# A change to a kernel

A Trainium2 kernel in raw Bass. Each change is traced through the code before it is run; then its result is given, and at the end why.

## The inputs

The reference program's inputs, by name, type and shape:

~~~text
L0_attn_x: float32 [2, 1024, 256]
L0_attn_Wq: float32 [256, 256]
L0_attn_Wk: float32 [256, 256]
L0_attn_Wv: float32 [256, 256]
L0_attn_Wo: float32 [256, 256]
L0_ffn_w_gate_up: float32 [2048, 256]
L0_ffn_w_down: float32 [256, 1024]
L1_attn_Wq: float32 [2048, 256]
L1_attn_Wk: float32 [512, 256]
L1_attn_Wv: float32 [512, 256]
L1_attn_Wo: float32 [256, 2048]
L1_attn_Wkc: float32 [32, 128]
L1_attn_Wgslc: float32 [16, 256]
L1_attn_Wgswa: float32 [16, 256]
L1_ffn_w_gate: float32 [1024, 256]
L1_ffn_w_up: float32 [1024, 256]
L1_ffn_w_down: float32 [256, 1024]
L2_attn_W_in: float32 [256, 4640]
L2_attn_b_in: float32 [4640]
L2_attn_conv_w: float32 [2560, 4]
L2_attn_conv_b: float32 [2560]
L2_attn_A_log: float32 [32]
L2_attn_D_param: float32 [32]
L2_attn_dt_bias: float32 [32]
L2_attn_norm_w: float32 [2048]
L2_attn_W_out: float32 [2048, 256]
L2_attn_b_out: float32 [256]
L2_attn_mup_vector: float32 [4640]
L2_ffn_w1: float32 [704, 256]
L2_ffn_w2: float32 [704, 256]
L2_ffn_w3: float32 [256, 704]
L3_attn_Ws: float32 [256, 32]
L3_attn_Wa: float32 [256, 32]
L3_attn_Wo: float32 [256, 256]
L3_attn_bo: float32 [256]
L3_ffn_router_w: float32 [256, 16]
L3_ffn_W1: float32 [16, 256, 512]
L3_ffn_W2: float32 [16, 512, 256]
~~~

## The kernel

This version passes the check below. Parts that the changes do not touch are left out, as marked.

~~~python
import numpy as np
from contextlib import ExitStack
import concourse.bass as bass
from concourse import mybir
F32 = mybir.dt.float32
U32 = mybir.dt.uint32
I32 = mybir.dt.int32
F32R = mybir.dt.float32r
ALU = mybir.AluOpType
ACT = mybir.ActivationFunctionType
AX = mybir.AxisListType
T = 2048
NT = 16
D = 256
NEG = -1.0e30
X0, XNT0, CONST0, WA0, WF0, WK0, EX0, END = 0, 4096, 8192, 9216, 22224, 28672, 52000, 53200
EW0 = END - 14 * 2048
R0 = END - 24832
# ... lines 19 to 21 left out
        self.sem, self.base = sem, base
class Waits:
    def __init__(self, engine):
        self.engine, self.had = engine, {}
    def wait_ge(self, signal, n):
        n = n + signal.base if n > 0 else 0
        if n > self.had.get(signal.sem.name, 0):
            self.had[signal.sem.name] = n
            self.engine.wait_ge(signal.sem, n)
class Slots:
    def __init__(self, n):
        self.n, self.at, self.freed = n, -1, [None] * n
    def take(self, name, count):
        self.at = (self.at + 1) % self.n
        before, self.freed[self.at] = self.freed[self.at], (name, count)
# ... lines 37 to 47 left out
        self.n, self.at = 0, {}
    def add(self, *key):
        self.n += 1
        self.at[key] = self.n
class Net:
    def __init__(self, nc, ctx, ins, outs):
        self.nc, self.ctx, self.ins, self.outs = nc, ctx, ins, outs
        with nc.sbuf_tensor("whole", [128, END], F32) as self.whole:
            pass
        self.front = ctx.enter_context(nc.sbuf_tensor("front", [128, R0], F32))
        with nc.sbuf_tensor("back", [128, END - R0], F32) as self.back:
            pass
        self.rounded = ctx.enter_context(nc.sbuf_tensor("rounded", [128, END - R0], F32R))
        self.PS = ctx.enter_context(nc.psum_tensor("ps", [128, 8, 512], F32))
# ... lines 62 to 64 left out
        self.xg = nc.dram_tensor("xg", (SLOTS * 128, 258), F32, kind="Internal").ap()
# ... lines 66 to 68 left out
        self.ident = self.sb(CONST0, 128)
        self.mask = self.sb(CONST0 + 128, 128)
        self.ones = self.sb(CONST0 + 256, 128)
# ... lines 72 to 90 left out
    def sbr(self, at, *shape):
        return self.view(self.rounded, at - R0, shape)
    def sbw(self, at, *shape):
        return self.view(self.whole, at, shape)
    def sb(self, at, *shape):
        if at >= R0:
            return self.view(self.back, at - R0, shape)
        return self.view(self.front, at, shape)
# ... lines 99 to 128 left out
        self.net = net
# ... lines 130 to 150 left out
        self.net, self.arrived, self.groups = net, arrived, groups
# ... lines 152 to 156 left out
    def __init__(self, net, name, pairs, more=0):
        self.net, self.pairs, self.after = net, pairs, []
# ... lines 159 to 165 left out
class Norm(Stage):
    def __init__(self, net, XN=None, work=WK0, x=None, inside=False, last=6):
        self.net, self.XN, self.x, self.inside, self.last = net, XN, x, inside, last
        self.st = net.sb(work, 16, 6)
# ... lines 170 to 174 left out
        self.add = net.flag("n_eps", 4 if inside else 0)
# ... lines 176 to 183 left out
        at = (self.last if g == 3 else 6) if self.inside else 2 * (g % 2)
# ... lines 185 to 203 left out
    def dve_stats(self, e, w, g):
        X, four = self.net.X, slice(4 * g, 4 * g + 4)
# ... lines 206 to 231 left out
class Ffn(Stage):
    def __init__(self, net, Wgu, Wd, load, norm, work=WK0, side=None, leave=True):
        self.net, self.Wgu, self.Wd, self.load, self.norm, self.side = net, Wgu, Wd, load, norm, side
        self.tmp = [net.sb(work + 512 * i, 512) for i in range(3)]
        self.H = [net.sb(work + 1536 + 4096 * i, 8, 512) for i in range(2)]
# ... lines 237 to 254 left out
    def pe(self, e, w):
        PS, XNT = self.net.PS, self.net.XNT
        w.wait_ge(self.load.arrived, self.load.total)
        for step in self.order.steps:
            n = self.order.no[step]
            if step[0] == "up":
                _, tt, f = step
                tok = slice(tt * 512, tt * 512 + 512)
# ... lines 263 to 287 left out
        for step in self.order.steps:
# ... lines 289 to 295 left out
    def dve(self, e, w):
        X, PS = self.net.X, self.net.PS
        for step in self.order.steps:
# ... lines 299 to 324 left out
        self.net, self.h = net, heads
# ... lines 326 to 335 left out
        net, h = self.net, self.h
# ... lines 337 to 346 left out
class Heads0(Stage):
    def __init__(self, net):
        self.net = net
        sb, sbr = net.sb, net.sbr
# ... lines 351 to 362 left out
        self.low = [sb(WF0 + 4096 + 1024 * i, 1024) for i in range(2)]
        self.nm = [sb(net.misc + 32 * i, 2, 4, 4) for i in range(2)]
        at = WK0
        self.QS = net.view(net.rounded, at - R0, (8, 1024)).rearrange("p (s h) t -> p s h t", s=2)
        self.KS = net.view(net.rounded, at + 8192 - R0, (8, 1024)).rearrange("p (s h) t -> p s h t", s=2)
        self.high = [sbr(at + 16384 + 1024 * i, 1024) for i in range(2)]
# ... lines 369 to 386 left out
        self.pn, self.an, self.dn, self.gn = [{s: i + 1 for i, s in enumerate(s for s in o if s[0] not in self.OWN)}
                                              for o in self.orders]
        ring = Slots(3)
        self.slot = {}
        for step in p:
# ... lines 392 to 397 left out
        self.products = net.flag("a_products", len(self.pn))
        self.activations = net.flag("a_activations", len(self.an))
        self.results = net.flag("a_dve_results", len(self.dn))
        self.pooled = net.flag("a_pool_results", len(self.gn))
# ... lines 402 to 490 left out
        i, before = self.slot[key]
# ... lines 492 to 497 left out
    def bank(self, key):
        return self.net.PS[:, 5 + self.slot[key][0], :]
# ... lines 500 to 511 left out
    def pe(self, e, w):
        net, PS, XNT, P = self.net, self.net.PS, self.net.XNT, self.products
        for step in self.orders[0]:
# ... lines 515 to 517 left out
            elif kind == "proj":
# ... lines 519 to 523 left out
                tok = slice(k // 2 * 1024 + tt * 512, k // 2 * 1024 + tt * 512 + 512)
# ... lines 525 to 529 left out
            elif kind == "v":
# ... lines 531 to 534 left out
                tok = slice(b * 1024 + i * 128, b * 1024 + i * 128 + 128)
# ... lines 536 to 615 left out
    def act(self, e, w):
        PS, A = self.net.PS, self.activations
        for step in self.orders[1]:
# ... lines 619 to 672 left out
    def dve(self, e, w):
        D, X = self.results, self.net.X
        for step in self.orders[2]:
# ... lines 676 to 758 left out
        G = self.pooled
        for step in self.orders[3]:
# ... lines 761 to 788 left out
    def rows(self, z, h, x, o):
# ... lines 790 to 834 left out
class Heads1(Stage):
    def __init__(self, net):
        self.net = net
        sb = net.sb
# ... lines 839 to 848 left out
        self.G = sb(WK0 + 13312, 16, 16)
        self.sg = sb(WK0 + 13568, 512)
        work = WK0 + 13568
        self.P = [sb(work + 4096 * i, 4, 1024) for i in range(2)]
        self.PT = [sb(work + 8192 + 512 * i, 512) for i in range(3)]
        self.st = [sb(net.misc + 32 * i, 4, 8) for i in range(2)]
# ... lines 855 to 865 left out
        self.ffn, self.Wd, self.before = ffn, Wd, before
        self.units = [(G, qt) for G in range(8) for qt in range(8)]
        p, a, d, g = self.orders = [self.order(k) for k in ("pe", "act", "dve", "pool")]
        self.pn, self.an, self.dn, self.gn = [{s: i + 1 for i, s in enumerate(s for s in o if s[0] not in self.OWN)}
                                              for o in self.orders]
        ring = Slots(3)
        self.slot = {}
        for step in p:
# ... lines 874 to 885 left out
        self.products = net.flag("b_products", len(self.pn))
        self.activations = net.flag("b_activations", len(self.an))
        self.results = net.flag("b_dve_results", len(self.dn))
        self.pooled = net.flag("b_pool_results", len(self.gn))
# ... lines 890 to 925 left out
        for n, (G, qt) in enumerate(self.units):
# ... lines 927 to 947 left out
        for G in range(8):
# ... lines 949 to 969 left out
    def bank(self, key):
        return self.net.PS[:, 4 + self.slot[key][0], :]
    def take(self, w, key):
        before = self.slot[key][1]
# ... lines 974 to 989 left out
    def pe(self, e, w):
        net, PS, XNT, P = self.net, self.net.PS, self.net.XNT, self.products
# ... lines 992 to 995 left out
        for step in self.orders[0]:
# ... lines 997 to 1013 left out
            elif kind == "v":
# ... lines 1015 to 1018 left out
                tok = slice(b * 1024 + i * 128, b * 1024 + i * 128 + 128)
# ... lines 1020 to 1022 left out
            elif kind == "proj":
                _, G, tt, h = step
                b, g = G // 4, G % 4
                tok = slice(b * 1024 + tt * 512, b * 1024 + tt * 512 + 512)
                c = (g * 4 + h) * 128
                o = self.take(w, step)
                for k in range(2):
                    W = self.Wk[:, k, g * 128:g * 128 + 128] if h < 0 else self.Wq[:, k, c:c + 128]
# ... lines 1031 to 1070 left out
    def act(self, e, w):
        PS, A = self.net.PS, self.activations
        for step in self.orders[1]:
# ... lines 1074 to 1109 left out
    def dve(self, e, w):
        X, D = self.net.X, self.results
        for step in self.orders[2]:
# ... lines 1113 to 1177 left out
    def pool(self, e, w):
        S = self.pooled
        for step in self.orders[3]:
# ... lines 1181 to 1188 left out
            elif kind == "rope":
# ... lines 1190 to 1192 left out
                e.tensor_scalar(dst, dst, self.scale, 1.0, ALU.mult, ALU.mult).then_inc(S.sem, 1)
            elif kind == "end":
# ... lines 1195 to 1197 left out
                e.tensor_scalar(self.P[n % 2][:, h, :nk], self.P[n % 2][:, h, :nk], self.st[n % 2][:, 3, h:h + 1], 1.0,
                                ALU.mult, ALU.mult).then_inc(S.sem, 1)
# ... lines 1200 to 1202 left out
class Clear(Stage):
    def __init__(self, net):
        self.net = net
# ... lines 1206 to 1214 left out
    def sp(self, e, w):
        xg = self.net.xg
        w.wait_ge(self.blank, 3)
        for c in range(2):
            e.dma_start(xg[:, 128 * c:128 * c + 128].rearrange("(a p) c -> p a c", p=128),
                        self.zero.unsqueeze(1).broadcast_to([128, SLOTS, 128])).then_inc(self.done.sem, 16)
        e.dma_start(xg[:, 256:258].rearrange("(a p) c -> p a c", p=128), self.spare).then_inc(self.done.sem, 16)
class Mamba(Stage):
    def __init__(self, net):
        self.net = net
        sb, m = net.sb, net.misc
# ... lines 1226 to 1233 stand in the diff
        self.mup, self.bin, self.cw, self.cb, self.Dv, self.nw = (v[:, 0:36], v[:, 36:72], v[:, 72:152], v[:, 152:172],
                                                                  v[:, 172:188], v[:, 188:204])
        self.bm = sb(m + 204, 36)
        self.dv = sb(m + 240, 4, 32)
        self.bout = sb(WK0 + 21520, 256)
        self.BC = sb(WK0, 4, 1024)
        self.BT = sb(WK0 + 4096, 8, 256)
        self.RAW = sb(WK0 + 6144, 2, 1032)
        self.XC = [sb(WA0 + 13376, 2, 1024), sb(WK0 + 8208, 2, 1024)]
        self.sq = [sb(WA0 + 16960 + 512 * i, 512) for i in range(2)]
        self.rs = [sb(EX0 + 1024 + 8 * i, 8) for i in range(2)]
# ... lines 1245 to 1259 stand in the diff
        self.late = Load(net, "w_attn_out", [(self.Wout, "l2_wout")])
class MambaSteps:
    def __init__(self, net, mem):
        self.net, self.m = net, mem
# ... lines 1264 to 1267 left out
        self.lin = s("d_lin", 4)
        self.exp = s("d_exp", 2)
        self.chain = s("d_chain", 15)
# ... lines 1271 to 1282 stand in the diff
        w.wait_ge(m.load.arrived, m.load.total)
        for k in range(2):
            for j in range(4):
# ... lines 1286 to 1289 left out
        for i in range(4):
            t = e.transpose(net.PS[:, 7, i * 128:i * 128 + 128], self.wide[:, i * 128:i * 128 + 128], net.ident)
        t.then_inc(self.back.sem, 1)
    def pe_piece(self, e, w, n):
        net, j = self.net, n - 14
# ... lines 1295 to 1301 stand in the diff
    def act_begin(self, e, w):
        w.wait_ge(self.mm, 1)
        e.activation(self.wide, self.net.PS[:, 6, :], ACT.Copy).then_inc(self.held.sem, 1)
    def act_piece(self, e, w, n):
# ... lines 1306 to 1309 left out
            e.activation(m.dv[:, 3, :], m.dv[:, 3, :], ACT.Exp).then_inc(self.exp.sem, 1)
        elif n == 13:
            w.wait_ge(self.a_in, 1)
# ... lines 1313 to 1321 stand in the diff
                e.activation(m.Wout[:, k, :], m.Wout[:, k, :], ACT.Copy, scale=m.nw[:, k:k + 1])
    def dve_begin(self, e, w):
        net, m, W, c = self.net, self.m, self.W, self.lin
        wide = lambda r: m.dv[:, r:r + 1, :].broadcast_to([128, 16, 32])
# ... lines 1326 to 1338 left out
    def dve_piece(self, e, w, n):
        net, m, W, R, c = self.net, self.m, self.W, self.rows, self.chain
# ... lines 1341 to 1366 left out
            w.wait_ge(self.exp, 2)
            e.tensor_tensor(W[1], m.dt, wide(3), ALU.mult).then_inc(self.a_in.sem, 1)
# ... lines 1369 to 1407 stand in the diff
            "dve": {"stats": (17.0, 18.0, 32.6, 33.6), "rows": (32.0, 32.1, 33.2, 34.0)},
            "pool": {"root": (17.5, 18.5, 32.7, 33.7)}}
    def __init__(self, net, mem, norm, clear):
        self.net, self.m, self.norm, self.clear = net, mem, norm, clear
# ... lines 1412 to 1418 left out
        self.orders = {"pe": p, "act": a, "dve": d, "pool": g}
        self.raws = [s[1:3] for s in p if s[0] == "raw" and s[3] == 0]
        self.raw = {r: i for i, r in enumerate(self.raws)}
        beside = [k for kinds in self.NORM.values() for k in kinds]
        self.pn, self.an, self.dn, self.gn = [{s: i + 1 for i, s in enumerate(s for s in o if s[0] not in beside)}
                                              for o in (p, a, d, g)]
        ring_a, ring_b = Slots(2), Slots(3)
        self.slot = {}
        for step in p:
# ... lines 1428 to 1433 left out
        self.products = net.flag("m_products", len(self.pn))
        self.activations = net.flag("m_activations", len(self.an))
        self.results = net.flag("m_dve_results", len(self.dn))
        self.pooled = net.flag("m_pool_results", len(self.gn))
        self.crep = [net.flag("m_crep%d" % i, 64 * 16) for i in range(2)]
        self.blank = net.flag("m_blank", 1)
    A, B, S, Y = (0, 1), (2, 3, 4), 7, (5, 6)
    def order(self, engine):
        at, steps = self.AT[engine], []
# ... lines 1443 to 1468 left out
    @staticmethod
    def where(n):
# ... lines 1471 to 1484 stand in the diff
    def taps(self, b, i):
        m = self.m
        return m.BC[:, i - 16, :] if i > 15 else m.XC[(i // 2) % 2][:, i % 2, :]
    def take(self, w, key, banks):
        i, before = self.slot[key]
# ... lines 1490 to 1496 left out
    def bank(self, key, banks):
        return self.net.PS[:, banks[self.slot[key][0]], :]
# ... lines 1499 to 1509 stand in the diff
                p = self.take(w, step, self.A)
                tok = slice(b * 1024 + tt * 512, b * 1024 + tt * 512 + 512)
                for k in range(2):
                    t = e.matmul(p, m.Win[:, k, col:col + 128], XNT[:, k, tok], start=(k == 0), stop=(k == 1))
                t.then_inc(P.sem, 1)
            elif kind == "bt":
                _, q, r = step
                p = self.take(w, step, self.B)
                w.wait_ge(self.activations, self.an["silu", q // 2, 16 + q % 2])
                for c in range(4):
                    t = e.transpose(p[:, c * 128:c * 128 + 128],
# ... lines 1521 to 1530 stand in the diff
                w.wait_ge(self.activations, self.an["silu", b, 2 * g + 1])
                for i in range(4):
                    c = c4 * 512 + (2 * step[2] + i // 2) * 128
                    t = e.transpose(p[:, i * 128:i * 128 + 128], m.XC[g % 2][:, i % 2, c:c + 128], ident)
# ... lines 1535 to 1551 stand in the diff
                p = self.take(w, step, self.A)
                for k in range(2):
                    t = e.matmul(p, m.Win[:, k, col:col + 128], XNT[:, k, tok], start=(k == 0), stop=(k == 1))
                t.then_inc(P.sem, 1)
            elif kind == "st":
                w.wait_ge(self.results, self.dn["bd", n])
# ... lines 1558 to 1598 stand in the diff
                        t = e.matmul(net.PS[r, self.Y[h // 2], v], H[q, :], m.CP[q, o], start=False, stop=True,
                                     skip_group_check=True)
                t.then_inc(P.sem, 1)
            elif kind == "var":
                p = self.take(w, step, self.A)
                w.wait_ge(self.pooled, self.gn["square", n])
# ... lines 1605 to 1608 left out
            elif kind == "out":
                p = self.take(w, step, self.A)
                w.wait_ge(self.pooled, self.gn["gate", n, 0])
                w.wait_ge(self.pooled, self.gn["gate", n, 1])
                for j in range(2):
                    c = c4 * 512 + (2 * step[2] + j) * 128
                    for k in range(2):
                        t = e.matmul(p[:, j * 256:j * 256 + 256], m.Y[:, k, c:c + 128], m.Wout[:, 2 * g + k, :],
                                     start=(k == 0), stop=(k == 1))
# ... lines 1618 to 1624 stand in the diff
        for step in self.orders["act"]:
            kind, n = step[:2]
            if kind == "raw":
# ... lines 1628 to 1633 left out
                e.activation(m.RAW[:, r % 2, 3 + tt * 512:3 + tt * 512 + 512], self.bank(step, self.A),
                             ACT.Identity, scale=m.mup[:, tile:tile + 1],
                             bias=m.bm[:, tile:tile + 1]).then_inc(A.sem, 1)
            elif kind == "silu":
# ... lines 1638 to 1640 left out
                e.activation(dst, dst, ACT.Silu, bias=m.cb[:, i:i + 1]).then_inc(A.sem, 1)
            elif kind == "bt":
                _, q, r = step
                w.wait_ge(self.products, self.pn[step])
                if q > 1:
                    w.wait_ge(self.results, self.dn["bd", 8 * q - 9])
                e.activation(m.BT[:, 4 * r:4 * r + 4, q % 2 * 128:q % 2 * 128 + 128],
                             self.bank(step, self.B).rearrange("p (a b) -> p a b", a=4), ACT.Copy).then_inc(A.sem, 1)
            elif kind == "cb":
                w.wait_ge(self.products, self.pn[step])
# ... lines 1651 to 1657 stand in the diff
                w.wait_ge(self.products, self.pn[step])
                if n > 0:
                    w.wait_ge(self.pooled, self.gn["gate", n - 1, s])
                e.activation(m.Z[s], self.bank(step, self.A), ACT.Silu, scale=m.mup[:, tile:tile + 1],
                             bias=m.bm[:, tile:tile + 1]).then_inc(A.sem, 1)
            elif kind == "square":
                s = step[2]
                c4 = n % 2
                w.wait_ge(self.pooled, self.gn["gate", n, s])
                if n > 0:
                    w.wait_ge(self.products, self.pn["var", n - 1])
                    w.wait_ge(self.pooled, self.gn["square", n - 1])
                e.activation(m.sq[s], m.Y[:, s, c4 * 512:c4 * 512 + 512], ACT.Square).then_inc(A.sem, 1)
            elif kind == "mean":
                w.wait_ge(self.products, self.pn["var", n])
                if n > 1:
                    w.wait_ge(A, self.an["out", n - 2, 0])
                    w.wait_ge(A, self.an["out", n - 2, 1])
                e.activation(m.rs[n % 2], self.bank(("var", n), self.A)[:, 0:8], ACT.Identity, scale=1.0 / 256.0,
                             bias=net.eps).then_inc(A.sem, 1)
            elif kind == "out":
# ... lines 1679 to 1681 left out
                w.wait_ge(self.pooled, self.gn["mean", n])
                if n > 0:
                    w.wait_ge(self.pooled, self.gn["out", n - 1, r])
# ... lines 1685 to 1687 left out
                t.then_inc(A.sem, 1)
            elif kind == "xnt":
                self.wait_read(w)
# ... lines 1691 to 1697 stand in the diff
            half = slice(c4 * 512, c4 * 512 + 512)
            four = slice(c4 * 4, c4 * 4 + 4)
            if kind == "tap":
                _, b, i, k = step
                dst = self.taps(b, i)
                if k == 1:
                    w.wait_ge(self.pooled, self.gn["raw", b, i])
                else:
                    w.wait_ge(D, self.dn["tap", b, i, k - 1])
                e.scalar_tensor_tensor(dst, m.RAW[:, self.raw[b, i] % 2, k:k + 1024], m.cw[:, i * 4 + k:i * 4 + k + 1],
                                       dst, ALU.mult, ALU.add).then_inc(D.sem, 1)
            elif kind == "scan":
# ... lines 1710 to 1723 stand in the diff
                                    [128, 2, 4, 64]), ALU.mult).then_inc(D.sem, 1)
            elif kind == "cp":
                p = self.bank(step, self.B)
# ... lines 1727 to 1765 stand in the diff
                tile = 2 * g + s
                w.wait_ge(self.products, self.pn["across", n])
# ... lines 1768 to 1770 left out
                e.scalar_tensor_tensor(m.Y[:, s, half], m.XC[g % 2][:, s, half], m.Dv[:, tile:tile + 1],
                                       net.PS[:, self.Y[s], :], ALU.mult, ALU.add).then_inc(D.sem, 1)
            elif kind == "stats":
                half = (14, 15, 30, 31)[n]
                w.wait_ge(self.clear.done, 48)
                w.wait_ge(self.pooled, self.gn["out", half, 0])
                w.wait_ge(self.pooled, self.gn["out", half, 1])
# ... lines 1778 to 1781 left out
    def pool(self, e, w):
        net, m, G = self.net, self.m, self.pooled
        e.memset(m.RAW[:, :, 0:3], 0.0).then_inc(self.blank.sem, 1)
        for step in self.orders["pool"]:
            kind, n = step[:2]
            if kind == "raw":
                _, b, i = step
                w.wait_ge(self.blank, 1)
                w.wait_ge(self.activations, self.an["raw", b, i, 0])
                w.wait_ge(self.activations, self.an["raw", b, i, 1])
                if i > 15:
                    q = 2 * b + i % 2
                    if q > 1:
                        w.wait_ge(self.products, self.pn["cb", 8 * q - 9])
                        w.wait_ge(self.results, self.dn["cp", 8 * q - 9])
                else:
                    before = b * 8 + i // 2 - 2
                    if before >= 0:
                        w.wait_ge(self.results, self.dn["end", 2 * before + 1, i % 2])
                e.tensor_scalar(self.taps(b, i), m.RAW[:, self.raw[b, i] % 2, 0:1024], m.cw[:, i * 4:i * 4 + 1], 1.0,
                                ALU.mult, ALU.mult).then_inc(G.sem, 1)
            elif kind == "sel":
                u = n // 2
# ... lines 1805 to 1817 stand in the diff
                y = m.Y[:, s, n % 2 * 512:n % 2 * 512 + 512]
                w.wait_ge(self.results, self.dn["end", n, s])
                w.wait_ge(self.activations, self.an["gate", n, s])
                e.tensor_tensor(y, y, m.Z[s], ALU.mult).then_inc(G.sem, 1)
            elif kind == "square":
                w.wait_ge(self.activations, self.an["square", n, 0])
                w.wait_ge(self.activations, self.an["square", n, 1])
# ... lines 1825 to 1829 left out
            elif kind == "out":
                b, g, c4 = self.where(n)
                i = b * 8 + c4 * 4 + 2 * step[2]
                w.wait_ge(self.activations, self.an[step])
                if n > 1:
                    w.wait_ge(G, self.gn["out", n - 2, step[2]])
# ... lines 1836 to 1839 left out
    def sp(self, e, w):
        m = self.m
        for n in range(self.N):
            b, g, c4 = self.where(n)
# ... lines 1844 to 1846 left out
            if n > 1:
                w.wait_ge(self.results, self.dn["cp", n - 2])
# ... lines 1849 to 1851 left out
class Quantize:
    def __init__(self, net):
        self.net = net
# ... lines 1855 to 1861 left out
        self.st = net.sb(WA0 + 10816, 12)
# ... lines 1863 to 1867 left out
        self.low = net.flag("q_low", 3)
        self.high = net.flag("q_high", 3)
# ... lines 1870 to 1873 left out
    def dve_piece(self, e, w, n):
        st = self.st
# ... lines 1876 to 1886 left out
        elif n in (8, 16, 24):
            k = n // 8 - 1
            W, Q = self.all3[k]
# ... lines 1890 to 1895 left out
class Ternary(Stage):
    def __init__(self, net, mem, q, steps, before):
        self.net, self.m, self.q, self.steps, self.before = net, mem, q, steps, before
        at = R0 + 256
        self.XP = [net.sbr(at + 2048 * i, 2, 2, 512) for i in range(2)]
        self.H = [net.sbr(at + 4096 + 1024 * i, 2, 512) for i in range(9)]
        self.tmp = [net.sb(at + 13312 + 512 * i, 512) for i in range(3)]
        self.prod = [net.sb(at + 14848 + 512 * i, 512) for i in range(3)]
# ... lines 1904 to 1926 left out
    def rows(f):
        return 64 if f == 5 else 128
    def pe(self, e, w):
        PS, q, norm = self.net.PS, self.q, self.before.norm
        for step in self.order.steps:
# ... lines 1932 to 1967 left out
    def high(self, e, w, n):
# ... lines 1969 to 1974 left out
        for step in self.order.steps:
# ... lines 1976 to 1997 left out
    def dve(self, e, w):
        X, PS = self.net.X, self.net.PS
        for step in self.order.steps:
# ... lines 2001 to 2022 left out
        net = self.net
        for step in self.order.steps:
# ... lines 2025 to 2045 left out
        sb = net.sb
# ... lines 2047 to 2059 left out
        self.G = [sb(MW + 258 * i, 258) for i in range(3)] + [sb(P0 + 1024 + 258 * i, 258) for i in range(5)]
# ... lines 2061 to 2066 left out
    def __init__(self, net, first, last, signal=None):
        self.net, self.first, self.last = net, first, last
        self.arrived = signal or net.flag("w_experts", 32 * 16)
        self.after = []
# ... lines 2071 to 2079 left out
        self.net, self.first, self.arrived, self.router, self.attend = net, first, arrived, router, attend
# ... lines 2081 to 2089 left out
class Bias3(Stage):
    def __init__(self, net, mem):
        self.net, self.m = net, mem
        self.added = net.flag("b_added", 16)
    def pool(self, e, w):
        X = self.net.X
# ... lines 2096 to 2098 left out
class Router(Stage):
    def __init__(self, net, mem, clear):
        self.net, self.m, self.clear = net, mem, clear
        MW, sb = mem.MW, net.sb
# ... lines 2103 to 2106 left out
        self.both, self.S, self.before = (sb(MW + 1280 + 256 * i, 16, 16) for i in range(3))
# ... lines 2108 to 2161 left out
    def pe_count(self, e, w):
# ... lines 2163 to 2169 left out
        e.matmul(PS[:, 5, 256:272], net.ones, self.S[:, :, 15], start=True, stop=True,
                 skip_group_check=True).then_inc(self.cum.sem, 1)
# ... lines 2172 to 2295 left out
class Attend3(Stage):
    def __init__(self, net, mem, router, bias, experts, units):
        self.net, self.m, self.router, self.bias, self.units = net, mem, router, bias, units
        self.experts = experts
        N = len(units)
# ... lines 2301 to 2372 left out
    def end(self, i):
# ... lines 2374 to 2437 left out
    def act(self, e, w):
        PS, A = self.net.PS, self.activations
# ... lines 2440 to 2511 left out
class Experts(Stage):
    def __init__(self, net, mem, router, weights):
# ... lines 2514 to 2521 left out
        N = len(self.G)
# ... lines 2523 to 2529 left out
    def pe_turn(self, e, w, s):
        N = len(self.G)
# ... lines 2532 to 2610 left out
    def sp(self, e, w):
        xg, N, att = self.net.xg, len(self.G), self.attend
# ... lines 2613 to 2622 left out
class Combine(Stage):
# ... lines 2624 to 2629 left out
    def dve(self, e, w):
        X, Y = self.net.X, self.m.YT
# ... lines 2632 to 2652 left out
def stages(net):
# ... lines 2654 to 2678 left out
    scan = MambaScan(net, m, Norm(net, last.XN, CONST0 + 784, inside=True), clear)
# ... lines 2680 to 2788 left out
~~~

## The check

Each version is built for the chip and then run in the instruction-level simulator with its race detector on. The run must end, and the outputs must be finite and agree with the reference within bounds. A version can fail by a data race, a semaphore race, a deadlock, NaN or inf, wrong values, a read of memory that it has not written, or a refusal by the build. The simulator fills memory that was never written with NaN and refuses most reads of bytes that still belong to an earlier tile. The race detector takes semaphore waits and drains, with what follows from them, as order. Queue order serves between TensorE's matmuls and transposes, except in the row-tile case below; on another engine it does not order a compute instruction's write after an earlier compute instruction's read, whatever the distance. It also counts as data races, when nothing orders them, two engines on one PSUM bank and 32-partition quadrant, reads included; two matmuls from different row tiles of one tiling mode into one bank and quadrant; and two Pool instructions in which different Q7 cores both read or both write the same 16 partitions, the cores being counted from each operand's start partition. A wait on an engine's compute instruction covers its earlier compute instructions. Most reads of SBUF or PSUM bytes last written under another tensor's name are refused, padding included.

## Change 1, to the kernel above

~~~diff
--- before.py
+++ after.py
@@ -1226,8 +1226,7 @@
         self.Win = sb(WA0, 2, 4640)
         self.Wout = sb(WA0 + 9280, 16, 256)
         self.Crep = sb(WA0 + 15936, 1024)
-        self.sel = [net.sbr(R0 + 128 * i, 128) for i in range(2)]
-        self.ident4 = sb(EX0, 512)
+        self.ident8 = sb(EX0, 512)
         self.dt = sb(EX0 + 512, 16, 32)
         self.vec = sb(m, 204)
         v = self.vec
@@ -1245,15 +1244,18 @@
         self.mhalf = sb(EX0 + 1048, 8)
         self.pair = net.sbr(EX0 + 1056, 64)
         self.XD = sb(WK0 + 10256, 8, 256)
-        self.LT = sb(WK0 + 12304, 4, 8, 128)
+        self.LT = sb(WK0 + 12304, 2, 4, 256).rearrange("p c h (i t) -> p c h i t", i=4)
+        self.H = [sb(WK0 + 14352 + 64 * i, 64) for i in range(8)]
+        self.selA = [net.sbr(WK0 + 14864 + 512 * i, 4, 128) for i in range(2)]
+        self.selP = [net.sbr(WK0 + 15888 + 256 * i, 2, 128) for i in range(2)]
         self.Y = sb(WK0 + 16400, 2, 1024)
         self.CP = sb(WK0 + 18448, 1024)
-        self.R = net.sbr(WK0 + 19472, 2048)
+        self.Ra = net.sbr(WK0 + 19472, 1024)
+        self.Rp = net.sbr(WK0 + 20496, 1024)
         self.Z = [sb(WK0 + 21520 + 512 * i, 512) for i in range(2)]
         self.Bd = sb(WK0 + 22544, 4, 4, 32)
-        self.H = [sb(WK0 + 23056 + 64 * i, 64) for i in range(4)]
-        self.ach = sb(m + 368, 8)
-        self.CB = sb(WA0 + 15424, 512)
+        self.ach = sb(WK0 + 23056, 16)
+        self.CB = sb(WA0 + 15424, 256)
         self.O = [sb(WA0 + 17984 + 512 * i, 512) for i in range(2)]
         self.load = Load(net, "w_attn", [(self.Win, "l2_win"), (self.vec, "l2_vec"),
                                          (self.dv, "l2_dt"), (self.bout, "l2_bout")])
@@ -1271,12 +1273,12 @@
         self.a_in = s("d_a_in", 1)
         self.a = s("d_a", 1)
         self.turned = s("d_turned", 4)
-        self.r = s("d_rows", 4)
+        self.r = s("d_rows", 8)
         self.prod = s("d_products", 17)
         self.high = s("d_high", 4)
         self.W = [net.sb(WA0 + 13376 + 512 * i, 16, 32) for i in range(6)]
         self.wide = net.sb(WA0 + 13376 + 512 * 5, 512)
-        self.rows = net.sb(WA0 + 16448, 2048)
+        self.rows = net.sb(WA0 + 16448, 1024)
     def pe_begin(self, e, w):
         net, m = self.net, self.m
         p = net.PS[:, 6, :]
@@ -1295,7 +1297,7 @@
         if 0 <= j < 4:
             w.wait_ge(self.a, 1)
             w.wait_ge(self.lin, 1)
-            w.wait_ge(self.r, j - 1)
+            w.wait_ge(self.r, 2 * j - 2)
             for i in range(4):
                 t = e.transpose(net.PS[0:32, 6 + j % 2, i * 128:i * 128 + 128], self.W[1][:, j * 4 + i, :], net.ident)
             t.then_inc(self.turned.sem, 1)
@@ -1313,9 +1315,10 @@
             e.activation(W[1], W[1], ACT.Exp, scale=-1.0).then_inc(self.a.sem, 1)
         elif n in (20, 21):
             w.wait_ge(self.prod, 17)
-            for j in (2 * n - 40, 2 * n - 39):
+            high, q = ((m.Ra, slice(0, 64)), (m.Rp, slice(64, 128)))[n - 20]
+            for j in range(2):
                 o = slice(j * 512, j * 512 + 512)
-                e.activation(m.R[0:64, o], self.rows[0:64, o], ACT.Copy).then_inc(self.high.sem, 1)
+                e.activation(high[q, o], self.rows[q, o], ACT.Copy).then_inc(self.high.sem, 1)
         if 10 <= n < 18:
             w.wait_ge(m.late.arrived, 16)
             for k in (2 * n - 20, 2 * n - 19):
@@ -1369,39 +1372,44 @@
         elif 15 <= n < 19:
             j = n - 15
             w.wait_ge(self.turned, j + 1)
-            e.tensor_copy(R[0:32, j * 512:j * 512 + 512], net.PS[0:32, 6 + j % 2, :]).then_inc(self.r.sem, 1)
-            w.wait_ge(self.r, j + 1)
+            for s in range(2):
+                e.tensor_copy(R[32 * s:32 * s + 32, j * 256:j * 256 + 256].rearrange("p (i t) -> p i t", i=4),
+                              net.PS[0:32, 6 + j % 2, :].rearrange("p (i s t) -> p s i t", i=4, s=2)[:, s]).then_inc(
+                                  self.r.sem, 1)
+            w.wait_ge(self.r, 2 * j + 2)
             for i in range(4 * j, 4 * j + 4):
-                o = slice(i * 128, i * 128 + 128)
-                e.tensor_tensor_scan(R[32:64, o], R[0:32, o], net.ones[0:32, :], 1.0, ALU.mult,
+                o = slice(i * 64, i * 64 + 64)
+                e.tensor_tensor_scan(R[64:128, o], R[0:64, o], net.ones[0:64, 0:64], 1.0, ALU.mult,
                                      ALU.mult).then_inc(self.prod.sem, 1)
         elif n == 19:
             w.wait_ge(self.prod, 16)
-            e.memset(R[0:32, 0:2048:128], 0.0).then_inc(self.prod.sem, 1)
+            e.memset(R[0:64, 0:1024:64], 0.0).then_inc(self.prod.sem, 1)
         elif n in (22, 23):
             w.wait_ge(self.prod, 17)
-            for j in (2 * n - 44, 2 * n - 43):
+            rounded, high, low = ((m.Ra, slice(0, 64), slice(64, 128)), (m.Rp, slice(64, 128), slice(0, 64)))[n - 22]
+            for j in range(2):
                 o = slice(j * 512, j * 512 + 512)
-                w.wait_ge(self.high, j + 1)
-                e.tensor_tensor(m.R[64:128, o], R[0:64, o], m.R[0:64, o], ALU.subtract)
+                w.wait_ge(self.high, 2 * n - 44 + j + 1)
+                e.tensor_tensor(rounded[low, o], R[high, o], rounded[high, o], ALU.subtract)
     def pool_begin(self, e, w):
         m, ident = self.m, self.net.ident
         e.memset(m.mhalf, -0.5)
         e.tensor_tensor(m.pair, ident[:, 0:64], ident[:, 64:128], ALU.add)
-        for i in range(4):
-            e.tensor_copy(m.ident4[:, i * 128:i * 128 + 128], ident)
+        e.tensor_tensor(m.ident8.rearrange("p (a b) -> p a b", a=8),
+                        ident[:, 0:64].unsqueeze(1).broadcast_to([128, 8, 64]),
+                        ident[:, 64:128].unsqueeze(1).broadcast_to([128, 8, 64]), ALU.add)
 class MambaScan(Stage):
     N = 32
     AT = {
-        "pe": {"raw": (-2.5, -2), "scan": (-1.1, -1, -0.8, -0.6), "xd": (-0.75, -0.6), "cp": (-0.2,),
-             "cb": (-0.74,), "st": (0.05,), "within": (0.25,), "across": (0.6,), "gate": (0.15, 0.3), "var": (1.45,),
+        "pe": {"raw": (-2.5, -2), "scan": (-1.1, -0.8), "xd": (-0.75, -0.6), "cp": (-0.2,),
+             "cb": (-0.74,), "st": (0.05, 0.2), "within": (0.25, 0.35), "across": (0.6,), "gate": (0.15, 0.3), "var": (1.45,),
              "out": (1.85, 2.2)},
         "act": {"raw": (-2.45, -2), "silu": (-1.4, -1.2), "cb": (-0.5,), "gate": (0.15, 0.35),
              "square": (1.05, 1.1), "mean": (1.45,), "out": (1.95, 2.2)},
         "dve": {"tap1": (-1.8, -1.7), "tap2": (-1.8, -1.5), "tap3": (-1.8, -1.4),
-             "scan": (-1, -0.8, -0.65, -0.5), "xd": (-0.65, -0.4), "cp": (-0.25,), "bd": (-0.4,), "cb": (-0.4,),
-             "h": (0.2, 0.3, 0.3, 0.5), "end": (0.65, 0.7)},
-        "pool": {"raw": (-2.45, -2.2), "sel": (-1.1,), "cb": (-0.5,), "gate": (0.55, 0.6), "square": (1.15,),
+             "scan": (-1, -0.65), "xd": (-0.65, -0.4), "cp": (-0.25,), "bd": (-0.4,), "cb": (-0.4,),
+             "h": (0.2, 0.2, 0.3, 0.3, 0.3, 0.3, 0.5, 0.5), "end": (0.65, 0.7)},
+        "pool": {"raw": (-2.45, -2.2), "sel": (-2.3,), "cb": (-0.5,), "gate": (0.55, 0.6), "square": (1.15,),
              "mean": (1.42,), "out": (1.85, 2.35)},
     }
     NORM = {"pe": {"turn": (32.5, 32.6, 33.3, 34.2)}, "act": {"xnt": (32.6, 32.7, 33.4, 34.3)},
@@ -1471,14 +1479,14 @@
         return n // 16, n // 2 % 8, n % 2
     @staticmethod
     def last_chunk(n, i):
-        return n % 2 == 1 and i == 3
+        return n % 2 == 1 and i == 7
     @staticmethod
     def state(n, i):
-        return n // 2 * 7 + n % 2 * 4 + i
+        return n // 2 * 15 + n % 2 * 8 + i
     @staticmethod
     def reader(st):
-        c = st % 7 + 1
-        return st // 7 * 2 + c // 4
+        c = st % 15 + 1
+        return st // 15 * 2 + c // 8
     def wait_read(self, w):
         for s in range(2):
             w.wait_ge(self.products, self.pn["gate", self.N - 1, s])
@@ -1499,11 +1507,12 @@
     def pe(self, e, w):
         net, m, P = self.net, self.m, self.products
         ident, XNT = net.ident, net.XNT
-        S = net.PS[:, self.S, 0:256].rearrange("p (c d) -> p c d", c=4)
+        S = net.PS[:, self.S, :].rearrange("p (c d) -> p c d", c=8)
         for step in self.orders["pe"]:
             kind, n = step[:2]
             b, g, c4 = self.where(n)
             tok = slice(b * 1024 + c4 * 512, b * 1024 + c4 * 512 + 512)
+            cols = slice(b * 512 + c4 * 256, b * 512 + c4 * 256 + 256)
             if kind == "raw":
                 _, b, i, tt = step
                 col = 2048 + i * 128
@@ -1521,10 +1530,12 @@
                                     m.BC[:, q % 2, r * 512 + c * 128:r * 512 + c * 128 + 128], ident)
                 t.then_inc(P.sem, 1)
             elif kind == "scan":
-                hh = 4 * g + step[2]
                 p = self.take(w, step, self.B)
-                e.matmul(p, m.pair[:, hh:hh + 1].broadcast_to([128, 128]), m.R[:, tok], start=True,
-                         stop=True).then_inc(P.sem, 1)
+                w.wait_ge(self.pooled, self.gn["sel", n // 2 * 2])
+                for j in range(2):
+                    t = e.matmul(p[:, 256 * j:256 * j + 256], m.selA[g % 2][:, 2 * step[2] + j, :], m.Ra[:, cols],
+                                 start=True, stop=True)
+                t.then_inc(P.sem, 1)
             elif kind == "xd":
                 p = self.take(w, step, self.B)
                 w.wait_ge(self.activations, self.an["silu", b, 2 * g])
@@ -1535,17 +1546,20 @@
                 t.then_inc(P.sem, 1)
             elif kind == "cp":
                 p = self.take(w, step, self.B)
-                w.wait_ge(self.pooled, self.gn["sel", n // 2 * 2])
-                e.matmul(p, m.sel[g % 2], m.R[:, tok], start=True, stop=True).then_inc(P.sem, 1)
+                for s in range(2):
+                    t = e.matmul(p.rearrange("p (i s t) -> p s i t", i=4, s=2)[:, s], m.selP[g % 2][:, s, :],
+                                 m.Rp[:, cols], start=True, stop=True)
+                t.then_inc(P.sem, 1)
             elif kind == "cb":
                 q = slice(32 * (g % 4), 32 * (g % 4) + 32)
                 p = self.take(w, step, self.B)
                 w.wait_ge(self.activations, self.an["silu", b, 16 + g // 4])
                 w.wait_ge(self.activations, self.an["silu", b, 18 + g // 4])
                 for i in range(4):
-                    o = slice(c4 * 512 + i * 128, c4 * 512 + i * 128 + 128)
-                    t = e.matmul(p[:, i * 128:i * 128 + 128], m.BC[q, g // 4, o], m.BC[q, 2 + g // 4, o], start=True,
-                                 stop=True)
+                    for s in range(2):
+                        o = slice(c4 * 512 + i * 128 + s * 64, c4 * 512 + i * 128 + s * 64 + 64)
+                        t = e.matmul(p[64 * s:64 * s + 64, i * 64:i * 64 + 64], m.BC[q, g // 4, o],
+                                     m.BC[q, 2 + g // 4, o], start=True, stop=True)
                 t.then_inc(P.sem, 1)
             elif kind == "gate":
                 col = (2 * g + step[2]) * 128
@@ -1558,41 +1572,50 @@
                 w.wait_ge(self.results, self.dn["xd", n, 0])
                 w.wait_ge(self.results, self.dn["xd", n, 1])
                 if n > 0:
-                    w.wait_ge(self.results, self.dn["h", n - 1, 3 if n % 2 else 2])
+                    w.wait_ge(self.results, self.dn["h", n - 1, 7 if n % 2 else 6])
+                s = step[2]
+                if s:
+                    w.wait_ge(P, self.pn["st", n, 0])
+                q = slice(64 * s, 64 * s + 64)
                 for i in range(4):
-                    if self.last_chunk(n, i):
+                    if self.last_chunk(n, 2 * i + s):
                         continue
                     for h in range(4):
-                        t = e.matmul(S[32 * h:32 * h + 32, i, :], m.Bd[:, i, h, :],
-                                     m.XD[:, 4 * c4 + i, h * 64:h * 64 + 64], start=True, stop=True)
+                        t = e.matmul(S[32 * h:32 * h + 32, 2 * i + s, :], m.Bd[q, i, h, :],
+                                     m.XD[q, 4 * c4 + i, h * 64:h * 64 + 64], start=True, stop=True)
                 t.then_inc(P.sem, 1)
             elif kind == "within":
                 w.wait_ge(self.results, self.dn["cb", n])
                 w.wait_ge(self.pooled, self.gn["cb", n])
                 w.wait_ge(self.results, self.dn["xd", n, 0])
                 w.wait_ge(self.results, self.dn["xd", n, 1])
+                if step[2]:
+                    w.wait_ge(P, self.pn["within", n, 0])
                 if n > 0:
                     w.wait_ge(self.results, self.dn["end", n - 1, 0])
                     w.wait_ge(self.results, self.dn["end", n - 1, 1])
                 for i in range(4):
                     c = 4 * c4 + i
-                    v = slice(i * 128, i * 128 + 128)
                     for h in range(4):
+                        s = h // 2 if step[2] == 0 else 1 - h // 2
+                        q = slice(64 * s, 64 * s + 64)
                         r = slice(64 * (h % 2), 64 * (h % 2) + 64)
-                        t = e.matmul(net.PS[r, self.Y[h // 2], v], m.XD[:, c, h * 64:h * 64 + 64], m.LT[:, h, c, :],
-                                     start=(i == 0), stop=True, skip_group_check=True)
+                        v = slice(i * 128 + s * 64, i * 128 + s * 64 + 64)
+                        t = e.matmul(net.PS[r, self.Y[h // 2], v], m.XD[q, c, h * 64:h * 64 + 64],
+                                     m.LT[q, c4, h, i, :], start=(i == 0 and step[2] == 0), stop=True,
+                                     skip_group_check=True)
                 t.then_inc(P.sem, 1)
             elif kind == "across":
                 w.wait_ge(self.results, self.dn["cp", n])
-                w.wait_ge(self.results, self.dn["h", n, 2])
-                for i in range(4):
-                    c = 4 * c4 + i
+                w.wait_ge(self.results, self.dn["h", n, 5])
+                for i in range(8):
+                    c = 8 * c4 + i
                     if c == 0:
                         continue
-                    o = slice(c * 128, c * 128 + 128)
-                    v = slice(i * 128, i * 128 + 128)
-                    w.wait_ge(self.results, self.dn[("h", n, i - 1) if i else ("h", n - 1, 3)])
-                    H = m.H[self.state(n, i - 1) % 4]
+                    o = slice(c * 64, c * 64 + 64)
+                    v = slice(i * 64, i * 64 + 64)
+                    w.wait_ge(self.results, self.dn[("h", n, i - 1) if i else ("h", n - 1, 7)])
+                    H = m.H[self.state(n, i - 1) % 8]
                     for h in range(4):
                         q = slice(32 * h, 32 * h + 32)
                         r = slice(64 * (h % 2), 64 * (h % 2) + 64)
@@ -1618,7 +1641,7 @@
                 t.then_inc(P.sem, 1)
             elif kind == "turn":
                 w.wait_ge(self.results, self.dn["end", self.N - 1, 1])
-                w.wait_ge(self.results, self.dn["h", self.N - 1, 2])
+                w.wait_ge(self.results, self.dn["h", self.N - 1, 6])
                 self.norm.pe_turn(e, w, n)
     def act(self, e, w):
         net, m, A = self.net, self.m, self.activations
@@ -1651,7 +1674,7 @@
                 if n > 0:
                     w.wait_ge(self.results, self.dn["cb", n - 1])
                     w.wait_ge(self.pooled, self.gn["cb", n - 1])
-                e.activation(m.CB, self.bank(step, self.B), ACT.Copy).then_inc(A.sem, 1)
+                e.activation(m.CB, self.bank(step, self.B)[:, 0:256], ACT.Copy).then_inc(A.sem, 1)
             elif kind == "gate":
                 s = step[2]
                 tile = 2 * self.where(n)[1] + s
@@ -1691,7 +1714,7 @@
                 self.norm.act_out(e, w, n)
     def dve(self, e, w):
         net, m, D = self.net, self.m, self.results
-        S = net.PS[:, self.S, 0:256].rearrange("p (c d) -> p c d", c=4)
+        S = net.PS[:, self.S, :].rearrange("p (c d) -> p c d", c=8)
         for step in self.orders["dve"]:
             kind, n = step[:2]
             b, g, c4 = self.where(n)
@@ -1710,14 +1733,14 @@
                 h = step[2]
                 w.wait_ge(self.products, self.pn[step])
                 if n > 1:
-                    w.wait_ge(self.products, self.pn["within", n - 2])
-                e.tensor_tensor_scan(m.LT[:, h, four, :].rearrange("p a b -> p (a b)"), self.bank(step, self.B),
-                                     m.ident4, 0.0, ALU.mult, ALU.add).then_inc(D.sem, 1)
+                    w.wait_ge(self.products, self.pn["within", n - 2, 1])
+                e.tensor_tensor_scan(m.LT[:, c4, 2 * h:2 * h + 2].rearrange("p h a b -> p (h a b)"), self.bank(step, self.B),
+                                     m.ident8, 0.0, ALU.mult, ALU.add).then_inc(D.sem, 1)
             elif kind == "xd":
                 c = c4 * 4 + 2 * step[2]
                 w.wait_ge(self.products, self.pn[step])
                 if n > 1:
-                    w.wait_ge(self.products, self.pn["within", n - 2])
+                    w.wait_ge(self.products, self.pn["within", n - 2, 1])
                 e.tensor_tensor(m.XD[:, c:c + 2, :].rearrange("p c (h d) -> p c h d", h=4),
                                 self.bank(step, self.B).rearrange("p (c h d) -> p c h d", c=2, h=4),
                                 m.dt[:, b * 8 + c:b * 8 + c + 2, 4 * g:4 * g + 4].unsqueeze(3).broadcast_to(
@@ -1727,39 +1750,39 @@
                 w.wait_ge(self.products, self.pn[step])
                 if n > 1:
                     w.wait_ge(self.products, self.pn["across", n - 2])
-                    for i in range(4):
+                    for i in range(8):
                         if not self.last_chunk(n - 2, i):
                             w.wait_ge(D, self.dn["h", n - 2, i])
-                e.tensor_copy(m.ach[:, four], p[:, 127:512:128])
+                e.tensor_copy(m.ach[:, 8 * c4:8 * c4 + 8], p[:, 63:512:64])
                 w.wait_ge(self.crep[c4], 64 * (n // 2 + 1))
                 e.tensor_tensor(m.CP[:, half], m.Crep[:, half], p, ALU.mult).then_inc(D.sem, 1)
             elif kind == "bd":
-                for h in range(4):
+                for h in range(2):
                     w.wait_ge(D, self.dn["scan", n, h])
                 w.wait_ge(self.activations, self.an["bt", n // 8, c4])
                 if n > 0:
-                    w.wait_ge(self.products, self.pn["st", n - 1])
+                    w.wait_ge(self.products, self.pn["st", n - 1, 1])
                 e.tensor_tensor(m.Bd, m.BT[:, four, 32 * g:32 * g + 32].unsqueeze(2).broadcast_to([128, 4, 4, 32]),
-                                m.LT[:, :, four, 127:128].rearrange("p h c o -> p c h o").broadcast_to(
+                                m.LT[:, c4, :, :, 63:64].rearrange("p h c o -> p c h o").broadcast_to(
                                     [128, 4, 4, 32]), ALU.mult).then_inc(D.sem, 1)
             elif kind == "cb":
                 w.wait_ge(D, self.dn["bd", n])
                 w.wait_ge(self.activations, self.an[step])
-                t = m.LT[:, 0:3, four, :].rearrange("p h a b -> p h (a b)")
-                e.tensor_tensor(t, t, m.CB.unsqueeze(1).broadcast_to([128, 3, 512]), ALU.mult).then_inc(D.sem, 1)
+                t = m.LT[:, c4, 0:3].rearrange("p h a b -> p h (a b)")
+                e.tensor_tensor(t, t, m.CB.unsqueeze(1).broadcast_to([128, 3, 256]), ALU.mult).then_inc(D.sem, 1)
             elif kind == "h":
                 i = step[2]
                 st = self.state(n, i)
-                w.wait_ge(self.products, self.pn["st", n])
-                if st > 3:
-                    w.wait_ge(self.products, self.pn["across", self.reader(st - 4)])
-                new, old = m.H[st % 4], m.H[(st - 1) % 4]
+                w.wait_ge(self.products, self.pn["st", n, 1])
+                if st > 7:
+                    w.wait_ge(self.products, self.pn["across", self.reader(st - 8)])
+                new, old = m.H[st % 8], m.H[(st - 1) % 8]
                 if c4 + i == 0:
                     e.tensor_copy(new, S[:, i, :]).then_inc(D.sem, 1)
                 else:
-                    w.wait_ge(D, self.dn[("h", n, i - 1) if i else ("h", n - 1, 3)])
+                    w.wait_ge(D, self.dn[("h", n, i - 1) if i else ("h", n - 1, 7)])
                     w.wait_ge(D, self.dn["cp", n])
-                    e.scalar_tensor_tensor(new, old, m.ach[:, 4 * c4 + i:4 * c4 + i + 1], S[:, i, :], ALU.mult,
+                    e.scalar_tensor_tensor(new, old, m.ach[:, 8 * c4 + i:8 * c4 + i + 1], S[:, i, :], ALU.mult,
                                            ALU.add).then_inc(D.sem, 1)
             elif kind == "end":
                 s = step[2]
@@ -1805,13 +1828,15 @@
                 g = u % 8
                 if u > 1:
                     w.wait_ge(self.products, self.pn["cp", n - 3])
-                e.tensor_copy(m.sel[g % 2].rearrange("p (a b) -> p a b", a=4),
-                              m.pair[:, 32 + 4 * g:36 + 4 * g].unsqueeze(2).broadcast_to(
-                                  [128, 4, 32])).then_inc(G.sem, 1)
+                both = m.pair.rearrange("p (s h) -> p s h", s=2)[:, :, 4 * g:4 * g + 4]
+                e.tensor_copy(m.selA[g % 2].rearrange("p h (s t) -> p h s t", s=2),
+                              both.rearrange("p s h -> p h s").unsqueeze(3).broadcast_to([128, 4, 2, 64]))
+                e.tensor_copy(m.selP[g % 2].rearrange("p s (h d) -> p s h d", h=4),
+                              both.unsqueeze(3).broadcast_to([128, 2, 4, 32])).then_inc(G.sem, 1)
             elif kind == "cb":
                 w.wait_ge(self.activations, self.an[step])
                 w.wait_ge(self.results, self.dn["bd", n])
-                t = m.LT[:, 3, n % 2 * 4:n % 2 * 4 + 4, :].rearrange("p a b -> p (a b)")
+                t = m.LT[:, n % 2, 3].rearrange("p a b -> p (a b)")
                 e.tensor_tensor(t, t, m.CB, ALU.mult).then_inc(G.sem, 1)
             elif kind == "gate":
                 s = step[2]
~~~

### Trace

1. The hunks, in order.
- `Mamba` buffers: `sel` goes, `ident4` becomes `ident8`. `LT` shrinks to 2048 words. `H` becomes 8 slots. `selA`, `selP`, `Ra`, `Rp` are new under `sbr`. `ach` moves and is 16 wide, `CB` is 256.
- `d_rows` total 4 to 8; `rows` 1024 wide; `pe_piece` waits `2 * j - 2`.
- `act_piece` 20, 21: copies into `Ra[0:64]`, `Rp[64:128]`.
- `dve_piece`: two copies per j, 64-wide scans into `R[64:128]`, memset, subtracts with swapped halves.
- `pool_begin`: `ident8` by one add.
- `AT`: scan 2 steps, st and within 2 steps, h 8 steps; state arithmetic modulo 15 and 8.
- PE: `S` is all of bank 7; scan, cp, cb, st, within, across use 64-token chunks.
- ACT cb, DVE scan/xd/cp/bd/cb/h, Pool sel/cb follow.

2. Addresses. R0 = 53200 − 24832 = 28368 < WK0 = 28672. `sb(WK0 + …)` is therefore `back`, and `sbr` is `rounded`. Offsets from WK0: XD 10256–12304, LT 12304–14352, H 14352–14864, selA 14864–15888, selP 15888–16400, Y from 16400, CP to 19472, Ra 19472–20496, Rp 20496–21520, Bd 22544–23056, ach 23056–23072. The ranges abut without overlap. Names: Pool writes selA and selP as `rounded` before PE reads them. ACT writes `Ra[0:64]` and `Rp[64:128]`; DVE writes `Ra[64:128]` and `Rp[0:64]`. All 128 partitions × 1024 columns of both are written under the name that reads them.

3. `rows` and `d_rows`. j=0 writes `R[0:32, 0:256]` and `R[32:64, 0:256]`, r reaches 2, wait 2. j=3 writes columns 768–1024, r = 8, the new total. The PE turn j=2 reuses bank 6 and waits r ≥ 2, both copies of j=0; j=3 waits 4, covering bank 7. Scans i=0..15 give prod 16, and the memset gives 17. The scan `R[64:128]` from `R[0:64]` and `ones[0:64, 0:64]` has both inputs starting at partition 0. The counts are consistent.

4. The subtracts. ACT increments high 1, 2 (Ra) and 3, 4 (Rp). n=22 waits 1, 2; n=23 waits 3, 4. For n=23 both inputs, `R[64:128]` and `Rp[64:128]`, start at 64, and the output is `Rp[0:64]`. The Trainium skill (VectorE: DVE Perf Modes) says the compiler refuses differing start partitions of SBUF inputs; these match. The subtracts carry no increment, as before; what orders them before the scan stage is left out.

5. sel. Pool copies selA, then selP with the increment; the check lets a wait cover earlier instructions. Operands start at partition 0 and span 128. PE scan waits `gn["sel", n // 2 * 2]`, and cp lost that wait. AT puts cp at n − 0.2 after scan at n − 1.1, so PE already holds it. Overwrite: sel for n=4 (u=2, slot 0) waits `pn["cp", 1]` at time 0.8, after scans of unit 1 at −0.1 and 0.2, the last readers of selA[0]. At time 1.7 that cp needs nothing later from Pool sel, so there is no cycle.

6. scan and cb on PE. scan: two K=128 matmuls into columns 0–256 and 256–512, `cols` ending at 1024 for b=1, c4=1. cb: operands on partitions q for all eight matmuls, so one row tile, output on column tiles 0 and 64, columns 0–256. ACT copies exactly 0:256. DVE scan writes heads 2h, 2h+1: 512 elements, against the 512 of bank and `ident8`. Shapes agree.

7. cp output. `p.rearrange("p (i s t) -> p s i t")[:, s]` is four runs of 64 columns, 256 in all, against 256 moving columns. Both s use start=True with disjoint columns and nothing accumulates. DVE reads `p[:, 63:512:64]`, 8 values, column i·128 + s·64 + 63 = chunk 2i+s, matching `ach[8*c4 + i]`. The Trainium skill does not say a strided matmul output is refused; it describes such outputs as setting bits on addressed columns, so they execute.

8. st: do row tiles meet in bank 7? s=0 reads partitions 0–63, s=1 partitions 64–127, both writing all quadrants of bank 7. `w.wait_ge(P, self.pn["st", n, 0])` separates them. st(n+1, 0) waits h(n, 6 or 7), which waited `pn["st", n, 1]`. At n=1, s=1, i=3 chunk 7 is skipped, and h reads chunks 0–6 only if `order` skips it too; those lines are left out. Closed by the two waits.

9. within. Step 0: h=0,1 take s=0 into bank 5, h=2,3 take s=1 into bank 6; one row tile per bank. Step 1 swaps them behind `pn["within", n, 0]`. Bits: i=0 of step 0 starts h=0 on quadrants 0–1 and h=1 on 2–3. Later matmuls find cleared bits and overwrite. Together both steps fill all 512 columns, so across accumulates. Sound.

10. within(n,1) against across(n). Across reads `H[q]` on 32 partitions, a different tile size from the 64-row within. It waits `dn["h", n, 5]`. Does that follow within(n,1)? h waits st(n,1) at 0.2, and within(n,1) is at 0.35, so no. The check counts row tiles of one tiling mode only: within is 64×64, across 32×64. Inside across, h=0 (rows 0–31) and h=1 (rows 32–63) share bank 5 on quadrants 0–1 and 2–3, disjoint; h=2,3 likewise in bank 6. Across i, the same h hits the same place. No pair of the counted kind arises.

11. H ring. n=0: states 0–7; n=1: 8–14; n=2: 15–22. Slot reuse: st=8 waits across `reader(0)` = 0. st=15 waits `reader(7)` = c 8, unit 1. st=22 (n=2, i=7) waits `reader(14)`: c = 15, 15//8 = 1, unit 1; state 14 feeds chunk 15 of unit 1. Last: n=31, st up to 239, reader(231) = 30. Across(1, i=0) reads `state(1, −1)` = 7, written by h(0,7), which it waits on. All readers precede in time. DVE write-after-read: h at st writes the slot read as `old` by st−7. The chain wait on h(i−1) covers it. For the copy at n=2, i=0, st(2,1) follows st(2,0), which waited h(1,6). `ach`: cp(n) waits every h of n−2. Turn waits h(31,6), the last reader of bank 7.

12. h(n,0) at 0.2 needs st(n,1), which needs only st(n,0), bd, xd and h(n−1), all earlier. Across(n) at 0.6 needs h up to 0.5. DVE scan(n+1, 1) at 0.35 needs PE scan at 0.2, whose slot waits come from left-out lines. PE within(n,0) needs end(n−1) at −0.3. No cycle appears in the printed waits. LT reuse waits within(n−2, 1), which waited both cb writers.

13. Weighing. No printed line yields a fault. The riskiest new accesses are the row-tile pairs in banks 5–7, closed by `w.wait_ge(P, self.pn["st", n, 0])` and `w.wait_ge(P, self.pn["within", n, 0])`. Residual risk lies in how the detector classes within against across, and in the left-out `order` and slot lines. The forecast is a pass.

Verdict before the run: it passes the check (chance of passing: 66 in 100).

### Result

The version passed the check. It also gave the right result on a Trainium2 chip.

## Why change 1 passed

A near version failed with a data race:

~~~text
PsumBankConflict: PSUM bank conflict (core 0): PE WRITE(ps) and the earlier PE WRITE(ps) both use PSUM bank 7, partitions 0-31, and nothing orders them: the earlier instruction is PE instruction #4814 and engine PE is only synchronized with PE instructions through #4799. PSUM collision: two Tensor Engine matmuls from different row tiles (stationary operands at SBUF partitions 0 and 64, tiling mode 64x32) write the same PSUM bank quadrant (partitions 0-31 and 0-31) without ordering. The PE array runs different row tiles of one tiling mode concurrently; on trn2 this is NRT error 1004 (PSUM_COLLISION) at 4 or more fp32 columns per matmul and silently wrong sums at 1-2 columns.
[cut]
~~~

From that version to this one:

~~~diff
--- before.py
+++ after.py
@@ -1575,4 +1575,6 @@
                     w.wait_ge(self.results, self.dn["h", n - 1, 7 if n % 2 else 6])
                 s = step[2]
+                if s:
+                    w.wait_ge(P, self.pn["st", n, 0])
                 q = slice(64 * s, 64 * s + 64)
                 for i in range(4):
@@ -1588,4 +1590,6 @@
                 w.wait_ge(self.results, self.dn["xd", n, 0])
                 w.wait_ge(self.results, self.dn["xd", n, 1])
+                if step[2]:
+                    w.wait_ge(P, self.pn["within", n, 0])
                 if n > 0:
                     w.wait_ge(self.results, self.dn["end", n - 1, 0])
@@ -1770,5 +1774,5 @@
                 i = step[2]
                 st = self.state(n, i)
-                w.wait_ge(self.products, self.pn["st", n, i % 2])
+                w.wait_ge(self.products, self.pn["st", n, 1])
                 if st > 7:
                     w.wait_ge(self.products, self.pn["across", self.reader(st - 8)])
~~~

The change cuts the scan into 64-token chunks, so `st` and `within` now take stationary operands from `q = slice(64 * s, 64 * s + 64)`: two row tiles. In `st`, both halves write `S[32 * h:32 * h + 32, 2 * i + s, :]`, all four quadrants of bank 7. The deciding rule stands in the message and in the Trainium skill (PSUM — Partial Sum Buffer): different row tiles of one tiling mode may not write one bank and quadrant unsynchronised, and TensorE queue order does not separate them. Disjoint columns do not help.

The near version lacked `w.wait_ge(P, self.pn["st", n, 0])`. Its message names bank 7, partitions 0-31, operands at partitions 0 and 64, mode 64x32. That fits `m.Bd[q, i, h, :]` at h=0, so #4814 is likely an s=0 matmul, met by an s=1 one. The wait holds s=1 until s=0 completes. Before the change these matmuls spanned 128 partitions, one row tile, so queue order served.

`within` has the same shape in banks 5 and 6, where step 1 swaps the halves; `pn["within", n, 0]` closes it (not run alone). The h wait on `pn["st", n, 1]` keeps VectorE reads of bank 7 away from the s=1 writes (not run alone). The chip run also gave the right result.

The trace in hindsight. Step 8 decided it, naming the bank 7 row-tile pair and `pn["st", n, 0]`; step 9 closed `within` likewise.

Step 8 holds: st(n+1, 0) waits h(n, 7) when n is even and h(n, 6) when odd, and each of those waited `pn["st", n, 1]`, as the step says. It did not add that the same h wait also keeps VectorE off bank 7 while the s=1 matmuls write. 

Steps 4, 8 and 12 rested on left-out lines (subtract ordering, `order`, slot waits). The pass settles those for the check, and also step 7's strided output and step 10's within-against-across doubt; the chip run agreed in values.

To carry over. When a change splits a 128-partition contraction into 64-partition halves, list for each PSUM bank and quadrant which row tiles write it, and find the wait or explicit drain between those of one tiling mode, even on TensorE's own queue. Check too that readers of that bank wait for the last half, not only the half holding their columns.
